# A change to a kernel

A Trainium2 kernel in raw Bass for eight cores. Each change is traced through the code before it is run; then its result is given, and at the end why.

## The inputs

The reference program's inputs, by name, type and shape, before any split over the cores:

~~~text
L0_attn_x: float32 [4, 2048, 2048]
L0_attn_g_norm: float32 [2048]
L0_attn_Wq: float32 [2048, 2048]
L0_attn_Wkv: float32 [2048, 256]
L0_attn_Wout: float32 [2048, 2048]
L0_attn_g_out: float32 [2048]
L0_ffn_w_gate: float32 [8192, 2048]
L0_ffn_w_up: float32 [8192, 2048]
L0_ffn_w_down: float32 [2048, 8192]
~~~

## The kernel

This version passes the check below. Parts that the changes do not touch are left out, as marked.

~~~python
import itertools
import numpy as np
import ml_dtypes
from contextlib import ExitStack
import concourse.bass as bass
import concourse.mybir as mybir
from concourse.bass_utils import run_bass_kernel_spmd
F32 = mybir.dt.float32
BF16 = mybir.dt.bfloat16
I32 = mybir.dt.int32
F8 = mybir.dt.float8e4
AF = mybir.ActivationFunctionType
ALU = mybir.AluOpType
AX = mybir.AxisListType
BF = ml_dtypes.bfloat16
EPS = 1e-5
D, S, SA, I = 2048, 1024, 2048, 8192
DC, H, TT, TA, AC = 16, 16, 8, 16, 64
NSL = 128
SL_A, SL_B, SL_C, SL_D = 32, 28, 64, 24
N1 = SL_A + SL_B + SL_C + SL_D
KD = N1 - NSL
ND = 64 - KD
OT = 26
VALUES_AT = ((), (), (0,), (1,), (2,), (3,), (4, 5), (6,), (7,), (8,), (9,), (10, 11), (12,), (13,), (14,), (15,))
NW, NG, QG = 8, 8, 8
MAGIC = 12582912.0
C_FW = float(np.float32(1.0) / np.float32(np.sqrt(np.float32(I))))
class Seq:
    def __init__(self, sem):
        self.sem, self.n = sem, 0
    def at(self, inst):
        inst.then_inc(self.sem, 1)
        self.n += 1
        return self.n
def build_program():
    nc = bass.Bass("TRN2", target_bir_lowering=False)
    def din(name, shape, dt=F32):
        return nc.dram_tensor(name, list(shape), dt, kind="ExternalInput").ap()
    x_own = din("x_own", [S, D]).rearrange("(t p) d -> t p d", p=128)
    x_oth = din("x_oth", [S, D]).rearrange("(t p) d -> t p d", p=128)
    g_normT = din("g_normT", [128, DC])
# ... lines 43 to 45 left out
    WoutG = din("WoutG", [4, 128, 4, D])
    WgT = din("WgT", [AC, 128, D])
    WuT = din("WuT", [AC, 128, D])
    WdT = din("WdT", [AC, 128, D])
    IDN = din("IDN", [128, 128], BF16)
    IDN32 = din("IDN32", [128, 128], F32)
    H128 = din("H128", [128, 128], BF16)
    H64x2 = din("H64x2", [128, 128], BF16)
    OUT = nc.dram_tensor("OUT", [S, D], F32, kind="ExternalOutput").ap().rearrange(
        "(t p) d -> t p d", p=128)
    s_scr = nc.dram_tensor("s_scr", [S, D], F32).ap().rearrange("(t p) d -> t p d", p=128)
    z1_scr = nc.dram_tensor("z1_scr", [NW, AC, 128, 256], BF16).ap()
    z1_rd = z1_scr.rearrange("w a (z q) f -> w (a z) q f", z=2)
    wd_scr = nc.dram_tensor("wd_scr", [128, AC, D], F8).ap()
    es = ExitStack()
    with es:
        def sbt(nm, shp, dt, st=es):
            return st.enter_context(nc.sbuf_tensor(nm, shp, dt))
        def pst(nm, shp, dt, st=es):
            return st.enter_context(nc.psum_tensor(nm, shp, dt))
        def sem(nm):
            return es.enter_context(nc.semaphore(nm))
        def sems(nm, n):
            return [sem(f"{nm}{i}") for i in range(n)]
        sid = sbt("sid", [128, 128], BF16)
        sh128 = sbt("sh128", [128, 128], BF16)
        sh64 = sbt("sh64", [128, 128], BF16)
        gT = sbt("gT", [128, DC], F32)
        epsB = sbt("epsB", [128, 4], F32)
        mB = sbt("mB", [128, 3], F32)
        thrB = sbt("thrB", [128, 3], F32)
        stats6 = sbt("stats6", [128, 2, 4, 6], F32)
        stats2 = sbt("stats2", [128, 2, 2], F32)
        sqv = sbt("sqv", [128, 2, 2], F32)
        rstd = sbt("rstd", [128, 2, 2], F32)
        nbias = sbt("nbias", [128, 2, 2], F32)
        wsum = sbt("wsum", [128, 3], F32)
        wdabs = sbt("wdabs", [128, AC], F32)
        amaxv = sbt("amaxv", [128, 1], F32)
        sclv = sbt("sclv", [128, 1], F32)
# ... lines 86 to 88 left out
        md128 = sbt("md128", [128, 1], F32)
        zmx = sbt("zmx", [128, NG], F32)
        zm1 = sbt("zm1", [128, 1], F32)
        zt2 = sbt("zt2", [128, NW], F32)
        zr = sbt("zr", [128, 1], F32)
        zsc = sbt("zsc", [128, 2], F32)
        s2md = sbt("s2md", [128, NW], F32)
        fx = ExitStack()
        ones32 = sbt("ones32", [128, 128], F32, fx)
        iaT = sbt("iaT", [128, DC, S], BF16, fx)
        aivB = sbt("aivB", [128, S], F32, fx)
        wraw = sbt("wraw", [128, 4, D], F32, fx)
        ph = ExitStack()
        sid32 = sbt("sid32", [128, 128], F32, ph)
        khT = sbt("khT", [128, SA], BF16, ph)
        vT1 = sbt("vT1", [128, TA, 132], BF16, ph)
        kss = sbt("kss", [128, TA], F32, ph)
        ksc = sbt("ksc", [128, TA], F32, ph)
        wabs = sbt("wabs", [128, NSL], F32, ph)
        ksqd = sbt("ksqd", [128, 128], BF16, ph)
        dg = sbt("dg", [128, 128], F32, ph)
        qss = sbt("qss", [128, 2, 4], F32, ph)
        qsd = sbt("qsd", [128, 2, 4], F32, ph)
        qrc = sbt("qrc", [128, 2, 4], F32, ph)
        avr = sbt("avr", [128, 3, 3], F32, ph)
        pw = ExitStack()
        xaT = sbt("xaT", [128, DC, S], BF16, pw)
# ... lines 116 to 142 left out
        pw.close()
        ph.close()
        pp = ExitStack()
        tp = [pst(f"tp{i}", [128, 1024], BF16, pp) for i in range(2)]
        kvp = pst("kvp", [128, 512], F32, pp)
        ktp = pst("ktp", [128, 1024], BF16, pp)
        qp = [pst(f"qp{i}", [128, 512], F32, pp) for i in range(3)]
        qtp = pst("qtp", [128, 1024], BF16, pp)
        pp.close()
        pp = ExitStack()
        psS = [pst(f"psS{i}", [128, 1024], F32, pp) for i in range(2)]
        pav = [pst(f"pav{i}", [128, 512], F32, pp) for i in range(3)]
        pot = pst("pot", [128, 1024], BF16, pp)
        pp.close()
        pp = ExitStack()
        pwo = [pst(f"pwo{i}", [128, D], F32, pp) for i in range(2)]
        pp.close()
        wsg = sbt("wsg", [128, 2, D], BF16, fx)
        wt = sbt("wt", [128, 2, 2, DC, 128], F8, fx)
        gs = sbt("gs", [128, 2, S], F32, fx)
        sg = sbt("sg", [128, 2, S], F32, fx)
        yv = sbt("yv", [128, S], F32, fx)
        yhi = sbt("yhi", [128, 2, S], BF16, fx)
        ylo = sbt("ylo", [128, 2, S], BF16, fx)
        z1st = sbt("z1st", [128, 2, NW, 2, 128], BF16, fx)
        wdraw = sbt("wdraw", [128, 3, D], F32, fx)
        wdsg = sbt("wdsg", [128, 2, D], BF16, fx)
        wd8s = sbt("wd8s", [128, 2, D], F8, fx)
        fx.close()
        pp = ExitStack()
        pg = pst("pg", [128, 1024], F32, pp)
        pu = pst("pu", [128, 1024], F32, pp)
        pz = pst("pz", [128, 1024], F32, pp)
        pm = pst("pm", [128, 512], F32, pp)
        pp.close()
        ph = ExitStack()
        wd8 = sbt("wd8", [128, AC, D], F8, ph)
        z1r = sbt("z1r", [128, 3, QG, 2, 128], BF16, ph)
        z2 = sbt("z2", [128, NG, 1024], F32, ph)
        qst = sbt("qst", [128, 2, 1024], BF16, ph)
        y2T = sbt("y2T", [128, AC, 128], BF16, ph)
        sil = sbt("sil", [128, 2, 512], F32, ph)
        sx = sbt("sx", [128, 2, 2, 512], F32, ph)
        ph.close()
        pp = ExitStack()
        pd = pst("pd", [128, 2048], F32, pp)
        pzw = [pst(f"pzw{i}", [128, 512], F32, pp) for i in range(2)]
        pt = [pst(f"pt{i}", [128, 1024], BF16, pp) for i in range(2)]
        pp.close()
        stage_end = sem("stage_end")
        vsem, asem = sem("vector_seq"), sem("scalar_seq")
        ld_const, ld_wkv, ld_go = sem("ld_const"), sem("ld_wkv"), sem("ld_go")
# ... lines 195 to 214 left out
        ld_wd, wd_abs, wd_sum, wd_bc, wd_thr = (sems("ld_wd", 3), sem("wd_abs"), sem("wd_sum"), sem("wd_bc"),
                                                sem("wd_thr"))
        wd_sgn, wd_q, st_wd = sem("wd_sgn"), sem("wd_q"), sems("st_wd", 2)
        ld_wd8, ld_z1 = sems("ld_wd8", NG), sems("ld_z1", 3)
        z2_mm, z2_ev, z_q, z_s2 = sem("z2_mm"), sem("z2_ev"), sem("z_q"), sem("z_s2")
        t_tr, t_ev, d_mm, d_silu, d_mul, o_rdy = (sem("t_tr"), sem("t_ev"), sem("d_mm"), sem("d_silu"),
                                                  sem("d_mul"), sem("o_rdy"))
        ld_sx, st_o = sems("ld_sx", 2), sems("st_o", 2)
        def end_stage(eng):
            eng.drain().then_inc(stage_end, 1)
        def begin_stage(eng, k):
            eng.wait_ge(stage_end, 5 * k)
        def wd_items(oc):
            if oc < OT:
                return range(ND * oc // OT, ND * (oc + 1) // OT)
            return range(ND + 64 * (oc - OT - 1) // (62 - OT), ND + 64 * (oc - OT) // (62 - OT)) if OT < oc < 63 else range(0)
        def slabs_a(i):
            return range(SL_A * i // TA, SL_A * (i + 1) // TA)
        def slabs_b(u):
            return range(SL_A + SL_B * u // 32, SL_A + SL_B * (u + 1) // 32)
        def slabs_c(h):
            k0 = SL_A + SL_B
            return range(k0 + SL_C * h // H, k0 + SL_C * (h + 1) // H)
        def slabs_d(t):
            k0 = SL_A + SL_B + SL_C
            return range(k0 + SL_D * t // 7, k0 + SL_D * (t + 1) // 7) if t < 7 else range(0)
        def on_act(k):
            return k < SL_A or k >= SL_A + SL_B + SL_C or (k < SL_A + SL_B and k % 2 == 0)
        act_count = list(itertools.accumulate(int(on_act(k)) for k in range(N1)))
        dve_count = [k + 1 - n for k, n in enumerate(act_count)]
        def slab_out(k):
            return wabs[:, k:k + 1] if k < NSL else wdabs[:, k - NSL:k - NSL + 1]
        def wait_slab_used(eng, k):
            if on_act(k):
                eng.wait_ge(m_act, act_count[k])
            else:
                eng.wait_ge(m_dve, dve_count[k])
        def wait_slab(eng, k):
            eng.wait_ge(ld_ring[k % 4], 16 * (k // 4 + 1))
        def sync_prog(sync):
            def ldslab(k):
                if k >= 4:
                    wait_slab_used(sync, k - 4)
                sync.dma_start(out=wraw[:, k % 4, :], in_=(WgT, WuT, WdT)[k // 64][k % 64]).then_inc(ld_ring[k % 4], 16)
            def ldx(i):
                if i >= 3:
                    if i - 3 < TT:
                        sync.wait_ge(i_q, i - 2)
                    else:
                        sync.wait_ge(xab_rdy, i - 2)
                sync.dma_start(out=xt[:, i % 3, :], in_=x_own[i] if i < TT else x_oth[i - TT]
                               ).then_inc(ld_x[i % 3], 16)
            ldx(0)
# ... lines 268 to 300 left out
            def ldgu(oc):
                for mi, w in enumerate((WgT, WuT)):
                    sl = 2 * mi + oc % 2
                    sync.wait_ge(w_q, 2 * (oc - 2) + mi + 1)
                    sync.dma_start(out=wraw[:, sl, :], in_=w[oc]).then_inc(ld_ring[sl], 16)
            def ldwd(k):
                if k >= 3:
                    if k - 3 < ND:
                        sync.wait_ge(wd_abs, k - 2)
                    else:
                        sync.wait_ge(wd_q, k - 2 - ND)
                sync.dma_start(out=wdraw[:, k % 3, :], in_=WdT[KD + k if k < ND else k - ND]).then_inc(ld_wd[k % 3], 16)
            def stz1(oc):
                sync.wait_ge(z_lo, oc + 1)
                sync.dma_start(out=z1_scr[:, oc, :, :].rearrange("w i f -> i w f"),
                               in_=z1st[:, oc % 2, :, :, :].rearrange("p w h t -> p w (h t)")
                               ).then_inc(st_z1[oc % 2], 16)
            ldwd(0)
            ldwd(1)
            for oc in range(AC):
                if oc + 2 < AC:
                    ldgu(oc + 2)
                for k in wd_items(oc):
                    if k >= ND:
                        j = k - ND
                        sync.wait_ge(wd_q, j + 1)
                        sync.dma_start(out=wd_scr[:, j, :], in_=wd8s[:, j % 2, :]).then_inc(st_wd[j % 2], 16)
                    if k + 2 < ND + 64:
                        ldwd(k + 2)
                if oc:
                    stz1(oc - 1)
            stz1(AC - 1)
            for b in range(2):
                sync.wait_ge(st_wd[b], 16 * 32)
                sync.wait_ge(st_z1[b], 16 * 32)
            end_stage(sync)
            begin_stage(sync, 2)
            def ldz1(m):
                if m >= 3:
                    sync.wait_ge(z2_mm, 2 * (m - 3) + 2)
                sync.dma_start(out=z1r[:, m % 3, :, :, :].rearrange("p q h t -> p q (h t)"),
                               in_=z1_rd[m // NG, :, (m % NG) * QG:(m % NG + 1) * QG, :]).then_inc(ld_z1[m % 3], 16)
            for m in range(NW * NG):
                ldz1(m)
                if 2 <= m < 2 + NG:
                    g = m - 2
                    sync.dma_start(out=wd8[:, g * QG:(g + 1) * QG, :], in_=wd_scr[:, g * QG:(g + 1) * QG, :]
                                   ).then_inc(ld_wd8[g], 16)
        def gpsimd_prog(gpsimd):
            gpsimd.wait_ge(ld_x[0], 16)
            gpsimd.dma_start(out=wkv[:], in_=WkvG).then_inc(ld_wkv, 16)
            for g in range(4):
                if g < 2:
                    gpsimd.wait_ge(xab_rdy, 5 + 5 * g)
                else:
                    gpsimd.wait_ge(q_mm, 8 * (g - 1))
                gpsimd.dma_start(out=wq[:, g % 2, :, :], in_=WqG[g]).then_inc(ld_wq[g % 2], 16)
            gpsimd.wait_ge(q_mm, 32)
            gpsimd.wait_ge(q_trev, 32)
            gpsimd.dma_start(out=goB[:], in_=g_outB).then_inc(ld_go, 16)
            for g in range(4):
                gpsimd.wait_ge(s_exp, TA * (3 * g + 2))
                gpsimd.dma_start(out=wout[:, g * 4:(g + 1) * 4, :], in_=WoutG[g]).then_inc(ld_wo[g], 16)
            end_stage(gpsimd)
            begin_stage(gpsimd, 1)
            end_stage(gpsimd)
            begin_stage(gpsimd, 2)
            def ldsx(n):
                c = slice((n % 4) * 512, (n % 4 + 1) * 512)
                gpsimd.dma_start(out=sx[:, n % 2, 0, :], in_=s_scr[n // 4][:, c]).then_inc(ld_sx[n % 2], 16)
                gpsimd.dma_start(out=sx[:, n % 2, 1, :], in_=x_own[n // 4][:, c]).then_inc(ld_sx[n % 2], 16)
            for b in range(2):
                gpsimd.wait_ge(st_s[b], 16 * (TT // 2))
            ldsx(0)
            ldsx(1)
            for n in range(4 * NW):
                c = slice((n % 4) * 512, (n % 4 + 1) * 512)
                gpsimd.wait_ge(o_rdy, n + 1)
                gpsimd.dma_start(out=OUT[n // 4][:, c], in_=sx[:, n % 2, 1, :]).then_inc(st_o[n % 2], 16)
                if n + 2 < 4 * NW:
                    gpsimd.wait_ge(st_o[n % 2], 16 * (n // 2 + 1))
                    ldsx(n + 2)
            for b in range(2):
                gpsimd.wait_ge(st_o[b], 16 * 2 * NW)
        def tensor_prog(tensor):
            def mm(out, w, x, start, stop, skip=False):
                return tensor.matmul(out, w, x, start=start, stop=stop, skip_group_check=skip)
            tensor.wait_ge(ld_const, 80)
            tensor.wait_ge(ones_rdy, 1)
            tensor.wait_ge(ld_wkv, 16)
            for i in range(TA):
                tensor.wait_ge(xab_rdy, i + 1)
                for g in range(2):
                    if i:
                        if i - 1 < TT:
                            tensor.wait_ge(i_trev, 2 * (i - 1) + g + 1)
                        else:
                            tensor.wait_ge(xtr_ev, 2 * (i - 1) + g + 1)
                    for j in range(8):
# ... lines 400 to 406 left out
                for c in range(DC):
                    lhs = xaT[:, c, i * 128:(i + 1) * 128] if i < TT else xoT[:, i % 2, c, :]
                    t = mm(kvp[:, 0:256], lhs, wkv[:, c, :], c == 0, c == DC - 1)
                t.then_inc(kv_mm, 1)
                tensor.wait_ge(k_ev, i + 1)
# ... lines 412 to 414 left out
                if i < TT:
# ... lines 416 to 423 left out
                    if i:
                        tensor.wait_ge(i_ai, i)
                    mm(qp[0][:, 0:128], ones32[:], dg[:], True, True).then_inc(i_bc, 1)
            def q_transp(u):
                tensor.wait_ge(q_n, u + 1)
                if u:
                    tensor.wait_ge(q_trev, u)
                for j in range(4):
                    t = tensor.transpose(qtp[:, j * 128:(j + 1) * 128], qn[:, u % 3, j * 128:(j + 1) * 128], sid[:])
                t.then_inc(q_tr, 1)
# ... lines 434 to 448 left out
            def scores(n):
                h, kc = n // TA, n % TA
                if n >= 2:
                    tensor.wait_ge(s_exp, n - 1)
                for ns in range(2):
                    t = mm(psS[n % 2][:, ns * 512:(ns + 1) * 512], khT[:, kc * 128:(kc + 1) * 128],
                           qhT[:, h, ns * 512:(ns + 1) * 512], True, True)
                t.then_inc(s_mm, 1)
# ... lines 457 to 470 left out
            def o_transp(h):
                tensor.wait_ge(av_ev, 3 * h + 3)
                if h:
                    tensor.wait_ge(o_trev, h)
                for q in range(TT):
                    t = tensor.transpose(pot[:, q * 128:(q + 1) * 128], oh[:, h % 2, q, :], sid[:])
                t.then_inc(o_tr, 1)
# ... lines 478 to 492 left out
            for t8 in range(TT):
                for c in range(DC):
                    for n in range(4):
                        if c == 0 and t8 >= 2:
                            tensor.wait_ge(w_ev, 4 * (t8 - 2) + n + 1)
                        t = mm(pwo[t8 % 2][:, n * 512:(n + 1) * 512], qhT[:, c, t8 * 128:(t8 + 1) * 128],
                               wout[:, c, n * 512:(n + 1) * 512], c == 0, c == DC - 1)
                t.then_inc(w_mm, 1)
            tensor.wait_ge(m_sum, 1)
            tensor.wait_ge(w_ev, 4 * (TT - 1))
            mm(pwo[0][:, 0:2], ones32[:], wsum[:, 0:2], True, True).then_inc(m_bc, 1)
            end_stage(tensor)
            begin_stage(tensor, 1)
            def chain(oc, mi):
                ps, done = ((pg, g_mm), (pu, u_mm))[mi]
                tensor.wait_ge(w_q, 2 * oc + mi + 1)
                if oc:
                    tensor.wait_ge((g_ev, y_rdy)[mi], oc)
                for c in range(DC):
                    for ns in range(2):
                        t = mm(ps[:, ns * 512:(ns + 1) * 512], wt[:, oc % 2, mi, c, :],
                               iaT[:, c, ns * 512:(ns + 1) * 512], c == 0, c == DC - 1)
                t.then_inc(done, 1)
            def hadamard(oc):
                tensor.wait_ge(y_lo, oc + 1)
                if oc:
                    tensor.wait_ge(z_lo, oc)
                for ns in range(2):
                    cols = slice(ns * 512, (ns + 1) * 512)
                    mm(pz[:, cols], sh128[:], yhi[:, oc % 2, cols], True, False)
                    t = mm(pz[:, cols], sh128[:], ylo[:, oc % 2, cols], False, True)
                t.then_inc(h_mm, 1)
            for oc in range(AC):
                chain(oc, 0)
                if oc > 0:
                    hadamard(oc - 1)
                if oc == OT:
                    tensor.wait_ge(wd_sum, 1)
                    mm(pm[:, 0:1], ones32[:], wsum[:, 2:3], True, True).then_inc(wd_bc, 1)
                chain(oc, 1)
            hadamard(AC - 1)
            end_stage(tensor)
            begin_stage(tensor, 2)
            def second(w, g):
                m = w * NG + g
                tensor.wait_ge(ld_z1[m % 3], 16 * (m // 3 + 1))
                for hb in range(2):
                    if m:
                        tensor.wait_ge(z2_ev, 2 * (m - 1) + hb + 1)
                    for k in range(4):
                        q = hb * 4 + k
                        ps = pzw[hb][:, k * 128:(k + 1) * 128]
                        mm(ps, z1r[:, m % 3, q, 0, :], sh64[:], True, False)
                        t = mm(ps, z1r[:, m % 3, q, 1, :], sh64[:], False, True)
                    t.then_inc(z2_mm, 1)
            def transp(w, g):
                m = w * NG + g
                tensor.wait_ge(z_q, m + 1)
                if m >= 2:
                    tensor.wait_ge(t_ev, m - 1)
                for k in range(QG):
                    t = tensor.transpose(pt[g % 2][:, k * 128:(k + 1) * 128], qst[:, g % 2, k * 128:(k + 1) * 128],
                                         sid[:])
                t.then_inc(t_tr, 1)
            def down(w, g):
                tensor.wait_ge(t_ev, w * NG + g + 1)
                if w == 0:
                    tensor.wait_ge(ld_wd8[g], 16)
                for k in range(QG):
                    q = g * QG + k
                    for n in range(4):
                        if q == 0 and w:
                            tensor.wait_ge(d_silu, 4 * (w - 1) + n + 1)
                        t = mm(pd[:, n * 512:(n + 1) * 512], y2T[:, q, :], wd8[:, q, n * 512:(n + 1) * 512],
                               q == 0, q == AC - 1)
                if g == NG - 1:
                    t.then_inc(d_mm, 1)
            for w in range(-2, NW):
                for g in range(NG):
                    if w >= 0:
                        down(w, g)
                    if 0 <= w + 1 < NW:
                        transp(w + 1, g)
                    if w + 2 < NW:
                        second(w + 2, g)
        def vector_prog(vector):
            vq = Seq(vsem)
            def after(n):
                vector.wait_ge(vsem, n)
            vector.memset(ones32[:], 1.0).then_inc(ones_rdy, 1)
            vector.memset(epsB[:, 0:1], EPS)
            vector.memset(epsB[:, 1:2], EPS * EPS)
            vector.memset(epsB[:, 2:3], 1e-12 / 16.0)
            vector.memset(epsB[:, 3:4], 1e-12 / 4096.0).then_inc(ones_rdy, 1)
            vector.memset(vT1[:, :, 128:129], 1.0)
            vector.wait_ge(ld_const, 80)
            def moments(i):
                p = i % 2
                vector.wait_ge(ld_x[i % 3], 16 * (i // 3 + 1))
                for c in range(4):
                    n = vq.at(vector.bn_stats(stats6[:, p, c, :], xt[:, i % 3, c * 512:(c + 1) * 512]))
                after(n)
                if i >= 2:
                    vector.wait_ge(nb_rdy, i - 1)
                    vector.wait_ge(std_rdy, i - 1)
                vector.bn_aggr(stats2[:, p, :], stats6[:, p, :, :]).then_inc(var_rdy, 1)
            def rscales(i):
                p = i % 2
                vector.wait_ge(std_rdy, i + 1)
                if i >= 2:
                    vector.wait_ge(xab_rdy, i - 1)
                    vector.wait_ge(xn_rdy, min(i - 1, TT))
                after(vq.at(vector.reciprocal(rstd[:, p, :], sqv[:, p, :])))
                vector.tensor_scalar(nbias[:, p, :], rstd[:, p, :], stats2[:, p, 0:1], -1.0, ALU.mult, ALU.mult
                                     ).then_inc(nb_rdy, 1)
# ... lines 608 to 624 left out
            def x_evict(i):
                for g in range(2):
                    dst = xaT[:, g * 8:g * 8 + 8, i * 128:(i + 1) * 128] if i < TT else xoT[:, i % 2, g * 8:g * 8 + 8, :]
                    vector.wait_ge(xtr, 2 * i + g + 1)
                    if i - 2 >= TT:
                        vector.wait_ge(kv_mm, i - 1)
                    vector.tensor_mul(dst, tp[g][:, :].rearrange("p (c t) -> p c t", c=8),
                                      gT[:, g * 8:g * 8 + 8].rearrange("p (c o) -> p c o", o=1).broadcast_to([128, 8, 128])
                                      ).then_inc(xtr_ev, 1)
            def kv_evict(i):
                vector.wait_ge(kv_mm, i + 1)
                vector.wait_ge(xtr, 2 * i + 2)
                vector.tensor_copy(xab[:, i % 2, 0:128], kvp[:, 0:128]).then_inc(k_ev, 1)
                vector.tensor_copy(vT1[:, i, 0:128], kvp[:, 128:256]).then_inc(v_ev, 1)
            def k_evict(i):
                vector.wait_ge(k_tr, i + 1)
                vector.tensor_copy(khT[:, i * 128:(i + 1) * 128], ktp[:, 0:128]).then_inc(k_trev, 1)
            def a_evict(i):
                vector.wait_ge(i_bc, i + 1)
                vector.tensor_copy(aivB[:, i * 128:(i + 1) * 128], qp[0][:, 0:128]).then_inc(i_ai, 1)
# ... lines 645 to 662 left out
            def slab_sum(k):
                wait_slab(vector, k)
                vector.tensor_reduce(slab_out(k), wraw[:, k % 4, :], AX.X, ALU.add, apply_absolute_value=True
                                     ).then_inc(m_dve, 1)
# ... lines 667 to 686 left out
            def o_evict(h):
                vector.wait_ge(o_tr, h + 1)
                vector.tensor_copy(qhT[:, h, :], pot[:, :]).then_inc(o_trev, 1)
# ... lines 690 to 735 left out
            after(vq.at(vector.tensor_scalar(mB[:, 0:2], pwo[0][:, 0:2], 1.0 / (I * D), EPS, ALU.mult, ALU.max)))
            vector.tensor_scalar_mul(thrB[:, 0:2], mB[:, 0:2], 0.5)
            vector.wait_ge(i_ai, TT)
            vector.tensor_scalar_mul(aivB[:], aivB[:], mB[:, 0:1])
# ... lines 740 to 743 left out
            def tern(oc):
                for mi in range(2):
                    sl = 2 * mi + oc % 2
                    vector.wait_ge(w_sgn, 2 * oc + mi + 1)
                    if oc >= 2:
                        vector.wait_ge((g_mm, u_mm)[mi], oc - 1)
                    vector.scalar_tensor_tensor(wt[:, oc % 2, mi, :, :], wraw[:, sl, :], thrB[:, mi:mi + 1],
                                                wsg[:, mi, :], ALU.is_gt, ALU.min, saturate=False).then_inc(w_q, 1)
            def y_low(oc):
                vector.wait_ge(y_hi, oc + 1)
                if oc >= 2:
                    vector.wait_ge(h_mm, oc - 1)
                vector.tensor_sub(ylo[:, oc % 2, :], yv[:], yhi[:, oc % 2, :]).then_inc(y_lo, 1)
            def z_low(oc):
                vector.wait_ge(z_hi, oc + 1)
                if oc >= 2:
                    vector.wait_ge(st_z1[oc % 2], 16 * (oc // 2))
                pzw3 = pz[:, :].rearrange("p (w f) -> p w f", w=NW)
                vector.tensor_sub(z1st[:, oc % 2, :, 1, :], pzw3, z1st[:, oc % 2, :, 0, :]).then_inc(z_lo, 1)
            tern(0)
            for oc in range(AC):
                b = oc % 2
                if oc:
                    y_low(oc - 1)
                if oc + 1 < AC:
                    tern(oc + 1)
                if oc == OT:
                    vector.wait_ge(wd_abs, ND)
                    vector.tensor_reduce(wsum[:, 2:3], wdabs[:], AX.X, ALU.add).then_inc(wd_sum, 1)
                vector.wait_ge(g_mm, oc + 1)
                if oc >= 2:
                    vector.wait_ge(g_silu, oc - 1)
                vector.tensor_mul(gs[:, b, :], pg[:, :], aivB[:]).then_inc(g_ev, 1)
                if oc:
                    z_low(oc - 1)
                if oc == OT:
                    vector.wait_ge(wd_bc, 1)
                    after(vq.at(vector.tensor_scalar(mB[:, 2:3], pm[:, 0:1], 1.0 / (I * D), EPS, ALU.mult, ALU.max)))
                    vector.tensor_scalar_mul(md128[:], mB[:, 2:3], 1.0 / 128.0)
                    vector.tensor_scalar_mul(thrB[:, 2:3], mB[:, 2:3], 0.5).then_inc(wd_thr, 1)
                for k in wd_items(oc):
                    if k >= ND:
                        j = k - ND
                        vector.wait_ge(wd_sgn, j + 1)
                        if j >= 2:
                            vector.wait_ge(st_wd[j % 2], 16 * (j // 2))
                        vector.scalar_tensor_tensor(wd8s[:, j % 2, :], wdraw[:, k % 3, :], thrB[:, 2:3],
                                                    wdsg[:, j % 2, :], ALU.is_gt, ALU.min, saturate=False
                                                    ).then_inc(wd_q, 1)
                vector.wait_ge(u_mm, oc + 1)
                vector.wait_ge(g_silu, oc + 1)
                if oc:
                    vector.wait_ge(y_lo, oc)
                vector.tensor_mul(yv[:], pu[:, :], sg[:, b, :]).then_inc(y_rdy, 1)
            y_low(AC - 1)
            z_low(AC - 1)
            end_stage(vector)
            begin_stage(vector, 2)
            def scales(w):
                after(vq.n)
                after(vq.at(vector.tensor_reduce(zm1[:], zmx[:], AX.X, ALU.max)))
                after(vq.at(vector.tensor_mul(zm1[:], zm1[:], amu[:, w:w + 1])))
                after(vq.at(vector.tensor_scalar_max(zt2[:, w:w + 1], zm1[:], EPS)))
                after(vq.at(vector.reciprocal(zr[:], zt2[:, w:w + 1])))
                vector.tensor_mul(s2md[:, w:w + 1], zt2[:, w:w + 1], md128[:]).then_inc(z_s2, 1)
                after(vq.at(vector.tensor_mul(zsc[:, w % 2:w % 2 + 1], zr[:], amu128[:, w:w + 1])))
            def quant(w, g):
                m = w * NG + g
                after(vq.at(vector.tensor_scalar(z2[:, g, :], z2[:, g, :], zsc[:, w % 2:w % 2 + 1], 127.0,
                                                 ALU.mult, ALU.min)))
                if m >= 2:
                    vector.wait_ge(t_tr, m - 1)
                vector.tensor_scalar(qst[:, g % 2, :], z2[:, g, :], MAGIC, -MAGIC, ALU.add, ALU.add).then_inc(z_q, 1)
            def zmax(w, g):
                vector.wait_ge(z2_ev, 2 * (w * NG + g) + 2)
                vq.at(vector.tensor_reduce(zmx[:, g:g + 1], z2[:, g, :], AX.X, ALU.max, apply_absolute_value=True))
            def residual(n):
                vector.wait_ge(d_silu, n + 1)
                vector.wait_ge(ld_sx[n % 2], 32 * (n // 2 + 1))
                vector.tensor_mul(sx[:, n % 2, 0, :], sx[:, n % 2, 0, :], sil[:, n % 2, :]).then_inc(d_mul, 1)
                vector.wait_ge(d_mul, n + 1)
                vector.tensor_add(sx[:, n % 2, 1, :], sx[:, n % 2, 1, :], sx[:, n % 2, 0, :]).then_inc(o_rdy, 1)
            for w in range(-2, NW + 1):
                if 0 <= w + 1 < NW:
                    scales(w + 1)
                    quant(w + 1, 0)
                for g in range(NG):
                    if 0 <= w + 1 < NW and g + 1 < NG:
                        quant(w + 1, g + 1)
                    if g == NG - 1 and 0 <= w < NW:
                        residual(4 * w)
                        residual(4 * w + 1)
                    if w + 2 < NW:
                        zmax(w + 2, g)
                    if g == 3 and w >= 1:
                        residual(4 * (w - 1) + 2)
                        residual(4 * (w - 1) + 3)
        def scalar_prog(scalar):
            def slab_sum(k, dump):
                wait_slab(scalar, k)
                if k:
                    scalar.wait_ge(m_act, act_count[k] - 1)
                scalar.activation(dump[:], wraw[:, k % 4, :], AF.Abs, accum_out=slab_out(k)).then_inc(m_act, 1)
            def deviation(i):
                p = i % 2
                scalar.wait_ge(var_rdy, i + 1)
                if i >= 2:
                    scalar.wait_ge(nb_rdy, i - 1)
                scalar.activation(sqv[:, p, 0:1], stats2[:, p, 1:2], AF.Sqrt, bias=epsB[:, 0:1])
                scalar.activation(sqv[:, p, 1:2], stats2[:, p, 1:2], AF.Sqrt, bias=epsB[:, 1:2], scale=1.0 + EPS
                                  ).then_inc(std_rdy, 1)
            def normalize(i):
                p, xs = i % 2, xt[:, i % 3, :]
                scalar.wait_ge(nb_rdy, i + 1)
                if i >= 2:
                    scalar.wait_ge(k_tr, i - 1)
                scalar.activation(xab[:, p, :], xs, AF.Identity, bias=nbias[:, p, 1:2], scale=rstd[:, p, 1:2]
                                  ).then_inc(xab_rdy, 1)
                if i < TT:
                    scalar.wait_ge(xab_rdy, i + 1)
                    scalar.activation(xs, xs, AF.Identity, bias=nbias[:, p, 0:1], scale=rstd[:, p, 0:1]
                                      ).then_inc(xn_rdy, 1)
            scalar.wait_ge(ones_rdy, 2)
            deviation(0)
            normalize(0)
            for i in range(TA):
# ... lines 870 to 879 left out
                if i < TT:
                    for g in range(2):
                        scalar.wait_ge(i_tr, 2 * i + g + 1)
                        scalar.copy(iaT[:, g * 8:g * 8 + 8, i * 128:(i + 1) * 128],
                                    tp[g][:, :].rearrange("p (c t) -> p c t", c=8)).then_inc(i_trev, 1)
                for k in ks[1:]:
                    slab_sum(k, dumpA)
            scalar.wait_ge(k_sq, TA)
            scalar.activation(ksc[:], kss[:], AF.Sqrt, bias=epsB[:, 2:3], scale=1.0 / 16.0).then_inc(k_std, 1)
            def q_evict(u):
                hg, tt = u // 8, u % 8
                scalar.wait_ge(q_tr, u + 1)
                scalar.copy(qhT[:, hg * 4:hg * 4 + 4, tt * 128:(tt + 1) * 128],
                            qtp[:, 0:512].rearrange("p (h t) -> p h t", h=4)).then_inc(q_trev, 1)
            for u in range(32):
# ... lines 895 to 922 left out
            for t in range(TT):
# ... lines 924 to 931 left out
                for n in range(4):
                    scalar.activation(sT[:, p, n * 512:(n + 1) * 512], pwo[p][:, n * 512:(n + 1) * 512], AF.Identity,
                                      bias=nbias[:, p, 0:1], scale=rstd[:, p, 0:1]).then_inc(w_ev, 1)
                for k in slabs_d(t):
                    slab_sum(k, dumpD)
            end_stage(scalar)
            begin_stage(scalar, 1)
            def sign(oc):
                for mi in range(2):
                    sl = 2 * mi + oc % 2
                    scalar.wait_ge(ld_ring[sl], 16 * (N1 // 4 + oc // 2 + 1))
                    if oc:
                        scalar.wait_ge(w_q, 2 * (oc - 1) + mi + 1)
                    scalar.activation(wsg[:, mi, :], wraw[:, sl, :], AF.Sign, bias=thrB[:, mi:mi + 1]
                                      ).then_inc(w_sgn, 1)
            def y_high(oc):
                scalar.wait_ge(y_rdy, oc + 1)
                if oc >= 2:
                    scalar.wait_ge(h_mm, oc - 1)
                scalar.copy(yhi[:, oc % 2, :], yv[:]).then_inc(y_hi, 1)
            def z_high(oc):
                scalar.wait_ge(h_mm, oc + 1)
                if oc >= 2:
                    scalar.wait_ge(st_z1[oc % 2], 16 * (oc // 2))
                scalar.copy(z1st[:, oc % 2, :, 0, :], pz[:, :].rearrange("p (w f) -> p w f", w=NW)).then_inc(z_hi, 1)
            sign(0)
            for oc in range(AC):
                if oc:
                    y_high(oc - 1)
                if oc + 1 < AC:
                    sign(oc + 1)
                scalar.wait_ge(g_ev, oc + 1)
                if oc >= 2:
                    scalar.wait_ge(y_rdy, oc - 1)
                scalar.activation(sg[:, oc % 2, :], gs[:, oc % 2, :], AF.Silu).then_inc(g_silu, 1)
                if oc:
                    z_high(oc - 1)
                for k in wd_items(oc):
                    scalar.wait_ge(ld_wd[k % 3], 16 * (k // 3 + 1))
                    if k < ND:
                        if k:
                            scalar.wait_ge(wd_abs, k)
                        scalar.activation(wdsg[:, 0, :], wdraw[:, k % 3, :], AF.Abs, accum_out=wdabs[:, KD + k:KD + k + 1]
                                          ).then_inc(wd_abs, 1)
                    else:
                        j = k - ND
                        if j == 0:
                            scalar.wait_ge(wd_thr, 1)
                            scalar.wait_ge(wd_abs, ND)
                        if j >= 2:
                            scalar.wait_ge(wd_q, j - 1)
                        scalar.activation(wdsg[:, j % 2, :], wdraw[:, k % 3, :], AF.Sign, bias=thrB[:, 2:3]
                                          ).then_inc(wd_sgn, 1)
            y_high(AC - 1)
            z_high(AC - 1)
            end_stage(scalar)
            begin_stage(scalar, 2)
            for w in range(-2, NW):
                for g in range(NG):
                    if g == NG - 1 and w >= 0:
                        scalar.wait_ge(d_mm, w + 1)
                        scalar.wait_ge(z_s2, w + 1)
                        for n in range(4 * w, 4 * w + 4):
                            if n >= 2:
                                scalar.wait_ge(d_mul, n - 1)
                            scalar.activation(sil[:, n % 2, :], pd[:, (n % 4) * 512:(n % 4 + 1) * 512], AF.Silu,
                                              scale=s2md[:, w:w + 1]).then_inc(d_silu, 1)
                    if 0 <= w + 1 < NW:
                        scalar.wait_ge(t_tr, (w + 1) * NG + g + 1)
                        scalar.copy(y2T[:, g * QG:(g + 1) * QG, :], pt[g % 2][:, :].rearrange("p (q t) -> p q t", q=QG)
                                    ).then_inc(t_ev, 1)
                    if w + 2 < NW:
                        for hb in range(2):
                            m = (w + 2) * NG + g
                            scalar.wait_ge(z2_mm, 2 * m + hb + 1)
                            if w + 1 >= 0:
                                scalar.wait_ge(z_q, (w + 1) * NG + g + 1)
                            scalar.copy(z2[:, g, hb * 512:(hb + 1) * 512], pzw[hb][:, :]).then_inc(z2_ev, 1)
        block = es.enter_context(nc.Block())
        block.tensor(tensor_prog)
        block.vector(vector_prog)
        block.scalar(scalar_prog)
        block.gpsimd(gpsimd_prog)
        block.sync(sync_prog)
    return nc
def _hadamard(n):
    h = np.array([[1.0]], dtype=np.float32)
    while h.shape[0] < n:
        h = np.block([[h, h], [h, -h]])
    return h.astype(np.float32)
def _slabs(w):
    w = np.asarray(w, np.float32).reshape(AC, 128, DC, 128)
    return np.ascontiguousarray(w.transpose(0, 3, 2, 1)).reshape(AC, 128, D)
def _down_rows(w):
    w = np.asarray(w, np.float32).reshape(D, AC, 2, 64)
    return np.ascontiguousarray(w.transpose(3, 1, 2, 0)).reshape(64, 128, D)
def kernel(L0_attn_x, L0_attn_g_norm, L0_attn_Wq, L0_attn_Wkv, L0_attn_Wout,
           L0_attn_g_out, L0_ffn_w_gate, L0_ffn_w_up, L0_ffn_w_down):
    X = np.ascontiguousarray(np.asarray(L0_attn_x, dtype=np.float32))
# ... lines 1031 to 1056 left out
    for c in range(8):
        b, hf = c // 2, c % 2
        out[b, hf * half:(hf + 1) * half] = res.results[c]["OUT"]
    return out
~~~

## The check

Each version is built for the chip and then run in the instruction-level simulator with its race detector on. The run must end, and the outputs must be finite and agree with the reference within bounds. A version can fail by a data race, a semaphore race, a deadlock, NaN or inf, wrong values, a read of memory that it has not written, or a refusal by the build. The simulator fills memory that was never written with NaN and refuses most reads of bytes that still belong to an earlier tile. The race detector takes semaphore waits and drains, with what follows from them, as order. Queue order serves between TensorE's matmuls and transposes, except in the row-tile case below; on another engine it does not order a compute instruction's write after an earlier compute instruction's read, whatever the distance. It also counts as data races, when nothing orders them, two engines on one PSUM bank and 32-partition quadrant, reads included; two matmuls from different row tiles of one tiling mode into one bank and quadrant; and two Pool instructions in which different Q7 cores both read or both write the same 16 partitions, the cores being counted from each operand's start partition. A wait on an engine's compute instruction covers its earlier compute instructions. Most reads of SBUF or PSUM bytes last written under another tensor's name are refused, padding included.

## Change 1, to the kernel above

~~~diff
--- before.py
+++ after.py
@@ -24,6 +24,8 @@
 OT = 26
 VALUES_AT = ((), (), (0,), (1,), (2,), (3,), (4, 5), (6,), (7,), (8,), (9,), (10, 11), (12,), (13,), (14,), (15,))
 NW, NG, QG = 8, 8, 8
+NRES = 24
+GRES = NRES // 8
 MAGIC = 12582912.0
 C_FW = float(np.float32(1.0) / np.float32(np.sqrt(np.float32(I))))
 class Seq:
@@ -61,6 +63,8 @@
     with es:
         def sbt(nm, shp, dt, st=es):
             return st.enter_context(nc.sbuf_tensor(nm, shp, dt))
+        def sbt_top(nm, shp, dt, st=es):
+            return st.enter_context(nc.sbuf_tensor(nm, shp, dt, side="right"))
         def pst(nm, shp, dt, st=es):
             return st.enter_context(nc.psum_tensor(nm, shp, dt))
         def sem(nm):
@@ -157,6 +161,7 @@
         pp = ExitStack()
         pwo = [pst(f"pwo{i}", [128, D], F32, pp) for i in range(2)]
         pp.close()
+        wd8k = sbt_top("wd8k", [128, NRES, D], F8)
         wsg = sbt("wsg", [128, 2, D], BF16, fx)
         wt = sbt("wt", [128, 2, 2, DC, 128], F8, fx)
         gs = sbt("gs", [128, 2, S], F32, fx)
@@ -176,7 +181,7 @@
         pm = pst("pm", [128, 512], F32, pp)
         pp.close()
         ph = ExitStack()
-        wd8 = sbt("wd8", [128, AC, D], F8, ph)
+        wd8 = sbt("wd8", [128, AC - NRES, D], F8, ph)
         z1r = sbt("z1r", [128, 3, QG, 2, 128], BF16, ph)
         z2 = sbt("z2", [128, NG, 1024], F32, ph)
         qst = sbt("qst", [128, 2, 1024], BF16, ph)
@@ -323,15 +328,16 @@
                 for k in wd_items(oc):
                     if k >= ND:
                         j = k - ND
-                        sync.wait_ge(wd_q, j + 1)
-                        sync.dma_start(out=wd_scr[:, j, :], in_=wd8s[:, j % 2, :]).then_inc(st_wd[j % 2], 16)
+                        if j >= NRES:
+                            sync.wait_ge(wd_q, j + 1)
+                            sync.dma_start(out=wd_scr[:, j, :], in_=wd8s[:, j % 2, :]).then_inc(st_wd[j % 2], 16)
                     if k + 2 < ND + 64:
                         ldwd(k + 2)
                 if oc:
                     stz1(oc - 1)
             stz1(AC - 1)
             for b in range(2):
-                sync.wait_ge(st_wd[b], 16 * 32)
+                sync.wait_ge(st_wd[b], 16 * (AC - NRES) // 2)
                 sync.wait_ge(st_z1[b], 16 * 32)
             end_stage(sync)
             begin_stage(sync, 2)
@@ -342,10 +348,10 @@
                                in_=z1_rd[m // NG, :, (m % NG) * QG:(m % NG + 1) * QG, :]).then_inc(ld_z1[m % 3], 16)
             for m in range(NW * NG):
                 ldz1(m)
-                if 2 <= m < 2 + NG:
-                    g = m - 2
-                    sync.dma_start(out=wd8[:, g * QG:(g + 1) * QG, :], in_=wd_scr[:, g * QG:(g + 1) * QG, :]
-                                   ).then_inc(ld_wd8[g], 16)
+                if NG - 1 <= m < 2 * NG - 1 - GRES:
+                    g = m - NG + 1 + GRES
+                    sync.dma_start(out=wd8[:, (g - GRES) * QG:(g - GRES + 1) * QG, :],
+                                   in_=wd_scr[:, g * QG:(g + 1) * QG, :]).then_inc(ld_wd8[g], 16)
         def gpsimd_prog(gpsimd):
             gpsimd.wait_ge(ld_x[0], 16)
             gpsimd.dma_start(out=wkv[:], in_=WkvG).then_inc(ld_wkv, 16)
@@ -556,22 +562,39 @@
                 t.then_inc(t_tr, 1)
             def down(w, g):
                 tensor.wait_ge(t_ev, w * NG + g + 1)
-                if w == 0:
+                if w == 0 and g >= GRES:
                     tensor.wait_ge(ld_wd8[g], 16)
                 for k in range(QG):
                     q = g * QG + k
+                    wrow = wd8k[:, q, :] if q < NRES else wd8[:, q - NRES, :]
                     for n in range(4):
                         if q == 0 and w:
                             tensor.wait_ge(d_silu, 4 * (w - 1) + n + 1)
-                        t = mm(pd[:, n * 512:(n + 1) * 512], y2T[:, q, :], wd8[:, q, n * 512:(n + 1) * 512],
+                        t = mm(pd[:, n * 512:(n + 1) * 512], y2T[:, q, :], wrow[:, n * 512:(n + 1) * 512],
                                q == 0, q == AC - 1)
                 if g == NG - 1:
                     t.then_inc(d_mm, 1)
-            for w in range(-2, NW):
+            for g in range(NG):
+                second(0, g)
+            transp(0, 0)
+            transp(0, 1)
+            for g in range(NG):
+                down(0, g)
+                if g < 3:
+                    transp(0, 2 * g + 2)
+                    transp(0, 2 * g + 3)
+                if g < 4:
+                    second(1, 2 * g)
+                    second(1, 2 * g + 1)
+                else:
+                    transp(1, 2 * g - 8)
+                    transp(1, 2 * g - 7)
+                    second(2, 2 * g - 8)
+                    second(2, 2 * g - 7)
+            for w in range(1, NW):
                 for g in range(NG):
-                    if w >= 0:
-                        down(w, g)
-                    if 0 <= w + 1 < NW:
+                    down(w, g)
+                    if w + 1 < NW:
                         transp(w + 1, g)
                     if w + 2 < NW:
                         second(w + 2, g)
@@ -785,9 +808,9 @@
                     if k >= ND:
                         j = k - ND
                         vector.wait_ge(wd_sgn, j + 1)
-                        if j >= 2:
-                            vector.wait_ge(st_wd[j % 2], 16 * (j // 2))
-                        vector.scalar_tensor_tensor(wd8s[:, j % 2, :], wdraw[:, k % 3, :], thrB[:, 2:3],
+                        if j >= NRES + 2:
+                            vector.wait_ge(st_wd[j % 2], 16 * ((j - NRES) // 2))
+                        vector.scalar_tensor_tensor(wd8k[:, j, :] if j < NRES else wd8s[:, j % 2, :], wdraw[:, k % 3, :], thrB[:, 2:3],
                                                     wdsg[:, j % 2, :], ALU.is_gt, ALU.min, saturate=False
                                                     ).then_inc(wd_q, 1)
                 vector.wait_ge(u_mm, oc + 1)
@@ -823,19 +846,35 @@
                 vector.tensor_mul(sx[:, n % 2, 0, :], sx[:, n % 2, 0, :], sil[:, n % 2, :]).then_inc(d_mul, 1)
                 vector.wait_ge(d_mul, n + 1)
                 vector.tensor_add(sx[:, n % 2, 1, :], sx[:, n % 2, 1, :], sx[:, n % 2, 0, :]).then_inc(o_rdy, 1)
-            for w in range(-2, NW + 1):
-                if 0 <= w + 1 < NW:
+            for g in range(NG):
+                zmax(0, g)
+            scales(0)
+            for g in range(NG):
+                quant(0, g)
+            for g in range(NG):
+                zmax(1, g)
+            scales(1)
+            for g in range(NG):
+                quant(1, g)
+                if g < 6:
+                    zmax(2, g)
+            residual(0)
+            residual(1)
+            zmax(2, 6)
+            zmax(2, 7)
+            for w in range(1, NW + 1):
+                if w + 1 < NW:
                     scales(w + 1)
                     quant(w + 1, 0)
                 for g in range(NG):
-                    if 0 <= w + 1 < NW and g + 1 < NG:
+                    if w + 1 < NW and g + 1 < NG:
                         quant(w + 1, g + 1)
-                    if g == NG - 1 and 0 <= w < NW:
+                    if g == NG - 1 and w < NW:
                         residual(4 * w)
                         residual(4 * w + 1)
                     if w + 2 < NW:
                         zmax(w + 2, g)
-                    if g == 3 and w >= 1:
+                    if g == 3:
                         residual(4 * (w - 1) + 2)
                         residual(4 * (w - 1) + 3)
         def scalar_prog(scalar):
@@ -986,27 +1025,51 @@
             z_high(AC - 1)
             end_stage(scalar)
             begin_stage(scalar, 2)
-            for w in range(-2, NW):
+            def silus(w):
+                scalar.wait_ge(d_mm, w + 1)
+                scalar.wait_ge(z_s2, w + 1)
+                for n in range(4 * w, 4 * w + 4):
+                    if n >= 2:
+                        scalar.wait_ge(d_mul, n - 1)
+                    scalar.activation(sil[:, n % 2, :], pd[:, (n % 4) * 512:(n % 4 + 1) * 512], AF.Silu,
+                                      scale=s2md[:, w:w + 1]).then_inc(d_silu, 1)
+            def t_evict(w, g):
+                scalar.wait_ge(t_tr, w * NG + g + 1)
+                scalar.copy(y2T[:, g * QG:(g + 1) * QG, :], pt[g % 2][:, :].rearrange("p (q t) -> p q t", q=QG)
+                            ).then_inc(t_ev, 1)
+            def z_evict(w, g):
+                m = w * NG + g
+                for hb in range(2):
+                    scalar.wait_ge(z2_mm, 2 * m + hb + 1)
+                    if w:
+                        scalar.wait_ge(z_q, m - NG + 1)
+                    scalar.copy(z2[:, g, hb * 512:(hb + 1) * 512], pzw[hb][:, :]).then_inc(z2_ev, 1)
+            for g in range(NG):
+                z_evict(0, g)
+            t_evict(0, 0)
+            t_evict(0, 1)
+            for g in range(NG):
+                if g < 3:
+                    t_evict(0, 2 * g + 2)
+                    t_evict(0, 2 * g + 3)
+                if g < 4:
+                    z_evict(1, 2 * g)
+                    z_evict(1, 2 * g + 1)
+                else:
+                    if g == NG - 1:
+                        silus(0)
+                    t_evict(1, 2 * g - 8)
+                    t_evict(1, 2 * g - 7)
+                    z_evict(2, 2 * g - 8)
+                    z_evict(2, 2 * g - 7)
+            for w in range(1, NW):
                 for g in range(NG):
-                    if g == NG - 1 and w >= 0:
-                        scalar.wait_ge(d_mm, w + 1)
-                        scalar.wait_ge(z_s2, w + 1)
-                        for n in range(4 * w, 4 * w + 4):
-                            if n >= 2:
-                                scalar.wait_ge(d_mul, n - 1)
-                            scalar.activation(sil[:, n % 2, :], pd[:, (n % 4) * 512:(n % 4 + 1) * 512], AF.Silu,
-                                              scale=s2md[:, w:w + 1]).then_inc(d_silu, 1)
-                    if 0 <= w + 1 < NW:
-                        scalar.wait_ge(t_tr, (w + 1) * NG + g + 1)
-                        scalar.copy(y2T[:, g * QG:(g + 1) * QG, :], pt[g % 2][:, :].rearrange("p (q t) -> p q t", q=QG)
-                                    ).then_inc(t_ev, 1)
+                    if g == NG - 1:
+                        silus(w)
+                    if w + 1 < NW:
+                        t_evict(w + 1, g)
                     if w + 2 < NW:
-                        for hb in range(2):
-                            m = (w + 2) * NG + g
-                            scalar.wait_ge(z2_mm, 2 * m + hb + 1)
-                            if w + 1 >= 0:
-                                scalar.wait_ge(z_q, (w + 1) * NG + g + 1)
-                            scalar.copy(z2[:, g, hb * 512:(hb + 1) * 512], pzw[hb][:, :]).then_inc(z2_ev, 1)
+                        z_evict(w + 2, g)
         block = es.enter_context(nc.Block())
         block.tensor(tensor_prog)
         block.vector(vector_prog)
~~~

### Trace

1. The hunks, in order.
 - Constants `NRES = 24`, `GRES = 3`; helper `sbt_top` with `side="right"`.
 - New SBUF tensor `wd8k` [128, 24, 2048] F8, lifetime `es`; `wd8` shrinks from 64 to 40 rows.
 - Sync stage 1: stores to `wd_scr` only for j >= 24; final `st_wd` count changes.
 - Sync stage 2: `wd8` loads move to other m, groups 3 to 7.
 - Tensor stage 2: `down` chooses `wd8k` or `wd8`; new order of `second`, `transp`, `down` for blocks 0 to 2 (`z1r`, `pzw`, `pt`, `y2T`, `pd`).
 - Vector stage 1: `wd8k` or `wd8s` as output, new `st_wd` wait.
 - Vector stage 2: new order of `zmax`, `scales`, `quant`, `residual`.
 - Scalar stage 2: helpers `silus`, `t_evict`, `z_evict` and a new order.

2. Space in stage 1.
 - `fx` holds `ones32` 512, `iaT` 32768, `aivB` 4096, `wraw` 32768, `wsg` 8192, `wt` 8192, `gs` 8192, `sg` 8192, `yv` 4096, `yhi` 4096, `ylo` 4096, `z1st` 8192, `wdraw` 24576, `wdsg` 8192, `wd8s` 4096: 160256 bytes.
 - `wd8k` adds 49152, giving 209408.
 - The printed permanent tensors, each rounded to 32 bytes, come to about 1824, giving 211232. The Trainium skill (SBUF size) puts the usable space at about 208 KiB = 212992.
 - About 1.7 KiB remains for left-out lines 86 to 88, whose sizes are not printed.

3. Space in stage 2: `wd8` 81920, `z1r` 12288, `z2` 32768, `qst` 4096, `y2T` 16384, `sil` 4096, `sx` 8192 make 159744. With `wd8k` and 1824 that is 210720. It fits on the printed numbers.

4. Who writes `wd8k` before it is read? Vector writes row j for j = 0..23 in stage 1, at oc >= 27, and drains in `end_stage`. Tensor reads it only after `begin_stage(tensor, 2)`. The name is the same, and fp8 rows of 2048 replace fp8 rows of 2048. The write comes after stage 0 has ended, so engine accesses of the attention buffers are ordered before it. The stage 0 stores are in left-out lines and are not judged.

5. `wd8s` and its counts.
 - j = 24 and 25 are the first two users and need no wait. j = 26 waits for `st_wd[0]` >= 16*((26-24)//2) = 16, the store of j = 24. j = 63 waits for `st_wd[1]` >= 16*19 = 304, the store of j = 61.
 - There are 40 stores, 20 per semaphore; `16 * (AC - NRES) // 2` = 320 = 16*20. Correct.
 - For j < 24 sync skips `wd_q >= j+1`, but `ldwd(k + 2)` still waits for `wd_q` >= k-ND = j (at j = 0 for `wd_abs` >= ND), which releases the `wdraw` slot it refills. Correct.

6. Sync stage 2 loads. m = 7..11 gives g = 3..7. g = 3 fills `wd8` rows 0..7 from scratch rows 24..31; g = 7 fills 32..39 from 56..63. `ldz1(7)` needs `z2_mm` >= 10, reached by `second(0, 4)`. `ldz1(11)` needs `z2_mm` >= 18, reached by `second(1, 0)` after `down(0, 0)`. The loads do not block `down(0, 3)` or `down(0, 7)`.

7. Is `y2T` overwritten too early? `t_evict(1, 0)` waits for `t_tr` >= 9, so for `transp(1, 0)`, which tensor issues after `down(0, 4)`. `transp(1, 6)` and `transp(1, 7)` follow `down(0, 7)`. Every group is read before its eviction, and tensor queue order with `t_tr` covers it.

8. Does block 0 proceed?
 - Vector does `zmax(0, 0..7)`, `scales(0)`, `quant(0, 0..7)`. `quant(0, 4)` needs `t_tr` >= 3, given by `transp(0, 2)`.
 - Tensor does `transp(0, 0)`, `transp(0, 1)`, `down(0, 0)`, `transp(0, 2)`, `transp(0, 3)`, `second(1, 0)`, `second(1, 1)`. The latter waits for `z2_ev` >= 17, the first half of `z_evict(1, 0)`, which needs `z2_mm` >= 17 and `z_q` >= 1.
 - `quant(0, 7)` needs `t_tr` >= 6, given at tensor trip g = 1. At g = 3 `second(1, 6)` and `second(1, 7)` run and scalar evicts them; `z2_ev` reaches 32, `t_tr` 8 and `t_ev` 8. Block 0 proceeds.

9. The hand-over to block 1. Vector passes `zmax(1, 0..7)` with `z2_ev` up to 32 and `scales(1)`. Then it runs:
 `quant(1, g)`
 `if g < 6: zmax(2, g)`
 - `quant(1, 0)`: m = 8, waits for `t_tr` >= 7, passes, `z_q` becomes 9.
 - `zmax(2, 0)`: waits for `z2_ev` >= 2*16+2 = 34.

10. Can `z2_ev` reach 34 while vector stands there?
 - Those two increments are the halves of `z_evict(2, 0)`. Scalar at g = 4 runs `t_evict(1, 0)`, `t_evict(1, 1)`, then `z_evict(2, 0)`.
 - `t_evict(1, 0)` waits for `t_tr` >= 9. Tensor at g = 4 runs `down(0, 4)` and `transp(1, 0)`; the latter waits for `z_q` >= 9, which holds.
 - `t_evict(1, 1)` waits for `t_tr` >= 10, from `transp(1, 1)`. That one begins with `tensor.wait_ge(z_q, m + 1)`, m = 9, so `z_q` >= 10.
 - `z_q` = 10 comes only from `quant(1, 1)`, which stands behind `zmax(2, 0)` on vector.
 - The circle is vector `zmax(2, 0)`, scalar `t_evict(1, 1)`, tensor `transp(1, 1)`, vector `quant(1, 1)`. Tensor's `second(2, 0)` is also behind `transp(1, 1)`, so `z2_mm` for m = 16 cannot arrive either.

11. Could another increment break it? `z_q` is incremented only in `quant`, `t_tr` only in `transp`, and `z2_ev` only in `z_evict`. The old order had one `transp(w + 1, g)` and one `second(w + 2, g)` per trip, which suited `quant(w+1, g+1)` before `zmax(w+2, g)`. The new pairs need two quants ahead of the first zmax, and vector supplies one. The stop does not depend on timing.

12. The remaining places. `silus(0)` would need `d_mul` >= 1 from `residual(0)`, which vector reaches after `quant(1, 7)` and `zmax(2, 5)`; that order would be workable. From w = 1 on, the loops have their old shape. These are not reached.

13. Weighing. The storage change, its counts and its space hold on the printed lines. The cycle in step 10 is certain on every schedule, at the first trips of the merged block 1 and block 2 work. The forecast is that stage 2 stops with vector at `z2_ev` >= 34, tensor at `z_q` >= 10 and scalar at `t_tr` >= 10: a deadlock.

Verdict before the run: it deadlocks (chance of passing: 2 in 100).

### Result

The version deadlocked.

~~~text
DeadlockException: Deadlock detected!
simulate(): machine quiescent with 5 timeline(s) still parked — deadlock:
  Core 0: DVE waits for ACT, ACT waits for PE, PE waits for DVE.
  Core 0: DVE is stuck at I-17056 (EventSemaphore, just before kernel.py:842): z2_ev (Sem205) is 32 and must be >= 34. ACT I-20483 (TensorCopy, kernel.py:1046) would add 1, but comes 4 instructions after I-20479, where ACT is stuck; 95 more instructions would add to it.
  Core 0: ACT is stuck at I-20479 (EventSemaphore, just before kernel.py:1038): t_tr (Sem208) is 9 and must be >= 10. PE I-10706 (Matmult, kernel.py:560) would add 1, but comes 9 instructions after I-10697, where PE is stuck; 54 more instructions would add to it.
  Core 0: PE is stuck at I-10697 (EventSemaphore, just before kernel.py:560): z_q (Sem206) is 9 and must be >= 10. DVE I-17061 (TensorScalarPtr, kernel.py:839) would add 1, but comes 5 instructions after I-17056, where DVE is stuck; 54 more instructions would add to it.
  Core 0: PL is stuck at I-20988 (EventSemaphore, just before kernel.py:385): o_rdy (Sem213) is 0 and must be >= 1. DVE I-17100 (TensorTensor, kernel.py:848) would add 1, but comes 44 instructions after I-17056, where DVE is stuck; 31 more instructions would add to it.
  Core 0: SP is stuck at I-22213 (EventSemaphore, just before kernel.py:347): z2_mm (Sem204) is 32 and must be >= 34. PE I-10716 (Matmult, kernel.py:393) would add 1, but comes 19 instructions after I-10697, where PE is stuck; 95 more instructions would add to it.
~~~

## Trying a fix

Step 10 found this circle. DVE holds at `z2_ev` 32 of 34 in `zmax(2, 0)`, ACT at `t_tr` 9 of 10 in `t_evict(1, 1)`, PE at `z_q` 9 of 10 in `transp(1, 1)`. A repair must put `quant(1, g + 1)` ahead of `zmax(2, g)`.

~~~diff
--- before.py
+++ after.py
@@ -855,6 +855,8 @@
                 zmax(1, g)
             scales(1)
+            quant(1, 0)
             for g in range(NG):
-                quant(1, g)
+                if g + 1 < NG:
+                    quant(1, g + 1)
                 if g < 6:
                     zmax(2, g)
~~~

Before `zmax(2, 0)`, `zmax(2, 2)` and `zmax(2, 4)`, `z_q` now reaches 10, 12 and 14, what each pair of `transp` needs. `quant(1, 7)` needs `t_tr` >= 14, given at trip 6, so `residual(0)` and `residual(1)` can release `silus(0)`. No count or space total changes. What remains is a fault hidden behind the deadlock, or a race on `wd8k` with a stage 0 store in left-out lines; both look less likely than a pass. Chance of passing: 88 in 100.

The patched version passed the check.

The run confirms the patched order, and the race detector reported nothing on `wd8k`, the risk that the forecast based on left-out lines; nothing ran on a chip. The patch cures the fault, adds no wait and keeps the storage change and the paired trips. "A repair must put `quant(1, g + 1)` ahead of `zmax(2, g)`" is too wide: with the paired trips kept, only g = 0, 2, 4 and 6 need it, and `quant(1, 7)` already stood ahead of `zmax(2, 6)`. Nor is it the only repair: tensor and scalar could instead alternate block 1's transposes with block 2's `second` and `z_evict`, one item at a time, as the passing kernel does.

## Why change 1 failed

Each engine's queue stops at its own wait, so a cycle among such waits ends the run on any schedule. The rule comes from the code: in the passing kernel `quant(w + 1, g + 1)` stood before `zmax(w + 2, g)`, one quant more than the single transpose per trip required. A chip would hang too; the Trainium skill (debugging hangs) lists unsatisfiable semaphore waits among the causes. No chip run is shown.

The trace in hindsight. The forecast was right. Step 10 decided it, and step 11 named the pairing that broke. The sums of 160256, 159744 and 210720 bytes and the `st_wd` counts recount correctly.

Step 2 left the stage 1 space open, resting on the left-out lines 86 to 88; the failing version was already built and simulated as far as stage 2, so it fits. Step 4 left the stage 0 stores unjudged for the same reason; the patched version keeps `wd8k`, and the detector accepted it. Step 12 called the later order workable; its `silus(0)` and residual order is unchanged in the patched version, which ran to the end.

To carry over. When the loops of several engines are regrouped from one item per trip to two, step through the first merged trip with semaphore values, and check that the producer issues both items before it waits for anything that the consumers issue after consuming both.
